# A change to a kernel

A Trainium2 kernel in Tile. Each change is traced through the code before it is run; then its result is given, and at the end why.

## The inputs

From the reference program:

~~~python
kernel_name = 'mk_xattn_ffn_d2_seqx_r4_43a457'
~~~

The reference program's inputs, by name, type and shape:

~~~text
x: float32 [16, 256, 256]
ctx_1024: float32 [16, 256, 256]
L0_xattn_igate_w: float32 [8, 768]
L0_xattn_igate_b: float32 [8]
L0_xattn_fgate_w: float32 [8, 768]
L0_xattn_fgate_b: float32 [8]
L0_xattn_ln_scale: float32 [256]
L0_ffn_gate_w: float32 [16, 256]
L0_ffn_Wg: float32 [16, 512, 256]
L0_ffn_Wu: float32 [16, 512, 256]
L0_ffn_Wd: float32 [16, 256, 512]
L0_ffn_Ws_g: float32 [512, 256]
L0_ffn_Ws_u: float32 [512, 256]
L0_ffn_Ws_d: float32 [256, 512]
L1_ffn_Wg: float32 [256, 8]
L1_ffn_bg: float32 [8]
L1_ffn_W1: float32 [8, 256, 1024]
L1_ffn_b1: float32 [8, 1024]
L1_ffn_W2: float32 [8, 1024, 256]
L1_ffn_b2: float32 [8, 256]
L1_ffn_gamma: float32 [256]
L1_ffn_beta: float32 [256]
~~~

## The kernel

This version passes the check below. Parts that the changes do not touch are left out, as marked.

~~~python
from contextlib import ExitStack
import concourse.bass as bass
import concourse.tile as tile
from concourse import mybir
from concourse.masks import make_identity
from concourse._compat import with_exitstack
# ... lines 7 to 12 stand in the diff
AX = mybir.AxisListType
PSUM = bass.MemoryType.PSUM
P = 128
B, S, D = 16, 256, 256
HB = B // 2
NT = B * S // P
NH, DH = 8, 32
E0, F0, CAP = 16, 512, 32
E1, H1 = 8, 1024
LN_EPS = 1e-5
CELL_EPS = 1e-6
BIG = 1e30
TT = 256
NJ = B * S * 2 // TT + E1 - 1
NU = B * S * 2 // TT + E1 // 2
NE = -((E1 * (TT - 1) - B * S) // TT)
RS = B * S
XROWS = E1 * RS + E1 * TT
INIT = 512
# ... lines 32 to 36 left out
PK = PK_B2 + D
LOWEST = -3e38
ENGINES = {getattr(mybir.EngineType, e) for e in ("PE", "Activation", "DVE", "SP")}
@with_exitstack
def xattn_ffn_kernel(ctx: ExitStack, tc: tile.TileContext, ins, out: bass.AP):
    nc = tc.nc
    x_d, ctx_d, ctxT_d = ins["x"], ins["ctx"], ins["ctxT"]
    const = ctx.enter_context(tc.tile_pool(name="const", bufs=1))
    stat = ctx.enter_context(tc.tile_pool(name="stat", bufs=2))
    xs = const.tile([P, NT, D], F32, name="xs")
# ... lines 47 to 49 left out
    ident = const.tile([P, P], F32, name="ident")
    make_identity(nc, ident)
    causal = const.tile([P, 3, P], F32, name="causal")
    nc.vector.memset(causal, 1.0)
    for k in (0, 2):
        nc.gpsimd.affine_select(
# ... lines 56 to 65 stand in the diff
                   allow_small_or_imprecise_dtypes=True)
    before_m = const.tile([P, P], F32, name="before_m")
    nc.vector.memset(before_m, 1.0)
    nc.gpsimd.affine_select(
        out=before_m, in_=before_m, pattern=[[1, P]], base=-1, channel_multiplier=-1,
        compare_op=ALU.is_ge, fill=0.0,
    )
    ones_m = const.tile([P, P], F32, name="ones_m")
    nc.vector.memset(ones_m, 1.0)
    idf = const.tile([P, NT], F32, name="idf")
    nc.gpsimd.iota(idf, pattern=[[P, NT]], base=0, channel_multiplier=1,
                   allow_small_or_imprecise_dtypes=True)
    dram = ctx.enter_context(tc.tile_pool(name="dram", bufs=1, space=DRAM))
# ... lines 79 to 96 left out
    def blank_rows(n, behind=None):
        for _ in range(n):
            store = next(blanks, None)
            if store is not None and behind is not None:
                tc.add_manual_dep(
                    store.ins, behind.ins.name,
                    mybir.DependencyInfo(mybir.DependencyClass.NoSync,
                                         mybir.DependencyReason.DATA),
                    reason="not before the loads of this batch",
                )
# ... lines 107 to 113 left out
    base = const.tile([P, 2], F32, name="base")
# ... lines 115 to 122 left out
    wg = const.tile([P, 2, E1], F32, name="wg1")
    bg = const.tile([P, E1], F32, name="bg1")
    nc.sync.dma_start(wg, ins["Wg1"].rearrange("(c p) e -> p c e", p=P))
    nc.sync.dma_start(bg, ins["bg"].partition_broadcast(P))
    gam = const.tile([P, D], F32, name="gam")
# ... lines 128 to 133 stand in the diff
        ve = stat.tile([P, n], F32, tag="rv_ve", name=f"{name}_ve", padded_shape=[P, NT])
        nc.vector.tensor_scalar(ve, var, eps, None, ALU.add)
        hi = stat.tile([P, n], I32, tag="rv_hi", name=f"{name}_hi", padded_shape=[P, NT])
        nc.vector.tensor_scalar(hi, ve.bitcast(I32), 1, None, ALU.logical_shift_right)
        if pool is None:
            r = stat.tile([P, n], F32, tag="rv_r", name=f"{name}_r", padded_shape=[P, NT])
        else:
            r = pool.tile([P, n], F32, tag=f"rv_{name[:2]}", name=f"{name}_r", bufs=4,
                          padded_shape=[P, 8])
        nc.vector.tensor_scalar(r.bitcast(I32), hi, -1.0, float(0x5F3759DF), ALU.mult, ALU.add)
        t = stat.tile([P, n], F32, tag="rv_t", name=f"{name}_t", padded_shape=[P, NT])
        for _ in range(3):
            nc.vector.scalar_tensor_tensor(t, r, -0.5, r, ALU.mult, ALU.mult)
            nc.vector.tensor_tensor(t, t, ve, ALU.mult)
            nc.vector.scalar_tensor_tensor(r, t, 1.5, r, ALU.add, ALU.mult)
        return r
    def stats(mv, i, src):
        st = stat.tile([P, 6], F32, tag="bnst", name="bnst", bufs=6)
        nc.vector.bn_stats(st, src)
        nc.vector.bn_aggr(mv[:, i, :], st)
    def new_mv(name):
        return stat.tile([P, NT, 2], F32, tag="mv", name=name)
# ... lines 156 to 178 stand in the diff
        nc.vector.memset(cneg, 0.0)
        nc.gpsimd.affine_select(
            out=cneg, in_=cneg, pattern=[[1, P]], base=0, channel_multiplier=-1,
            compare_op=ALU.is_ge, fill=-BIG,
# ... lines 183 to 185 left out
        nc.gpsimd.affine_select(
            out=bmk, in_=bmk, pattern=[[-DH, 4], [0, DH]], base=0, channel_multiplier=1,
            compare_op=ALU.is_ge, fill=0.0,
        )
        nc.gpsimd.affine_select(
# ... lines 191 to 222 stand in the diff
                    stats(mv1, i, xs[:, 8 * k + i, :])
                r1 = rsqrt_v(mv1[:, :, 1], 8, f"r1_{k}")
                nr1 = gp.tile([P, 8], F32, tag="nr1", name=f"nr1_{k}", bufs=2)
                nc.vector.scalar_tensor_tensor(nr1, mv1[:, :, 0], -1.0, r1, ALU.mult, ALU.mult)
                for b in range(4 * k, 4 * k + 4):
# ... lines 228 to 230 left out
                    nc.scalar.activation(q[:, 1, :], xs[:, 2 * b + 1, :], AF.Identity,
                                         bias=nr1[:, i + 1 : i + 2], scale=r1[:, i + 1 : i + 2])
                    pt = ps_t.tile([P, 2, S], F32, tag="pt", name=f"pt_{b}")
                    for c in range(2):
                        for th in range(2):
                            nc.tensor.transpose(
# ... lines 237 to 252 stand in the diff
            nc.scalar.activation(gs.rearrange("p b s -> p (b s)"),
                                 gps.rearrange("p k c -> p (k c)"), AF.Identity, bias=gb)
            g_d = dram.tile([2, P, S], F32, name="g_d")
            for j in range(4):
# ... lines 257 to 264 left out
            nc.sync.dma_start(ig, g_d[0])
            ef = gp.tile([P, S], F32, name="ef")
            nc.vector.scalar_tensor_tensor(ef, fg, -1.0, fg, ALU.mult, ALU.min)
            nc.scalar.activation(ef, ef, AF.Exp)
# ... lines 269 to 274 stand in the diff
            nc.vector.tensor_tensor(aa, ig, cs, ALU.subtract)
            Mx = gp.tile([P, S], F32, name="Mx")
# ... lines 277 to 299 stand in the diff
            for th in range(2):
                nc.tensor.transpose(pw[:, 1, th * P : (th + 1) * P], nm[:, th * P : (th + 1) * P],
                                    ident)
# ... lines 303 to 349 stand in the diff
                    bmk.rearrange("p j e -> p (j e)").unsqueeze(1).to_broadcast([P, 2, P]),
                    ALU.mult, ALU.mult,
                )
                zc = zcs[b % 2]
                for c in range(2):
                    nc.vector.scalar_tensor_tensor(
# ... lines 356 to 402 stand in the diff
                        if th:
                            for j in range(4):
                                rows = slice(DH * j, DH * (j + 1))
                                nc.tensor.matmul(hT[rows, c, cols], bd[:, c, rows], qg[:, c, :],
                                                 start=True, stop=False)
                        for j in range(4):
                            rows = slice(DH * j, DH * (j + 1))
# ... lines 410 to 513 stand in the diff
    hid = work.enter_context(tc.tile_pool(name="e_hid", bufs=2, reuse_waits="tile"))
# ... lines 515 to 537 stand in the diff
        for f in fns:
            m, f = f if isinstance(f, tuple) else (1, f)
            after(n, f, *args)
# ... lines 541 to 543 left out
        for fn, args in later.pop(now[0], []):
# ... lines 545 to 554 left out
    nc.sync.dma_start(wsg, ins["Ws_gT"].rearrange("(c p) f -> p c f", p=P))
    nc.sync.dma_start(wsu, ins["Ws_uT"].rearrange("(c p) f -> p c f", p=P))
    nc.sync.dma_start(wsd, ins["Ws_dT"].rearrange("(c p) d -> p c d", p=P))
# ... lines 558 to 585 stand in the diff
                nc.tensor.transpose(pt[:, k, :], h2[:, k, c * P : (c + 1) * P], ident)
            if c == 0:
                nc.scalar.copy(h2T_of(g)[:, c], pt)
            else:
                nc.vector.tensor_copy(h2T_of(g)[:, c], pt)
    def logits(g):
        if g % 4 == 0:
            lgs[g // 4] = ps_t.tile([P, 512], F32, tag="pt", name=f"lg_{g // 4}")
# ... lines 594 to 606 left out
        pl = ps_a.tile([P, 2, 2, 4, 32], F32, tag="pa", name=f"lt_{hb}")
# ... lines 608 to 640 left out
            ps = ps_a.tile([P, 2, P], F32, tag="pa", name=f"scT_{hb}", padded_shape=[P, 4, P])
# ... lines 642 to 658 left out
        for k, src in enumerate((ix, ch["w"])):
# ... lines 660 to 671 left out
        at = tp.tile([P, 2, E0], F32, tag="at", name=f"at_{hb}", bufs=1)
# ... lines 673 to 680 left out
        four = slice(4 * g, 4 * g + 4)
# ... lines 682 to 731 left out
        pt = ps_t.tile([P, 2, 2, P], F32, tag="pt", name=f"xt_{k}")
# ... lines 733 to 791 left out
    def fetch_1(p, at):
# ... lines 793 to 797 left out
        for b in (2 * p, 2 * p + 1):
            kT = cp.tile([P, 2, S], F32, tag="kT", name=f"kT_{b}", bufs=2)
            nc.sync.dma_start(kT, ctxT_d[b].rearrange("(c p) s -> p c s", p=P))
            at["kT"].append(kT)
    def stats_of(p, at, name):
        at["mv"] = mv = tp.tile([P, 4, 2], F32, tag=name, name=f"{name}_{p}")
        for k in range(4):
            stats(mv, k, xs[:, 4 * p + k, :])
# ... lines 806 to 812 stand in the diff
            nc.scalar.activation(outs[k], xs[:, 4 * p + k, :], AF.Identity,
                                 bias=nr[:, k : k + 1], scale=r[:, k : k + 1])
    def attend_3(p, at):
# ... lines 816 to 820 left out
            kk = ps_a.tile([P, 4, P], F32, tag="pa", name=f"kk_{b}")
# ... lines 822 to 831 left out
    def attend_4(p, at):
        for m in range(2):
            sm, q = at["sm"][m], at["q"][m]
            pp = ps_a.tile([P, 2, D], F32, tag="pa", name=f"pp_{2 * p + m}")
# ... lines 836 to 838 left out
            nc.vector.tensor_tensor(q, q, pp, ALU.add)
            two = slice(4 * p + 2 * m, 4 * p + 2 * m + 2)
            nc.vector.tensor_tensor(xs[:, two, :], xs[:, two, :], q, ALU.add)
# ... lines 842 to 848 stand in the diff
        normalized(p, at, [sts[k // 2][:, k % 2, 0, 0:D] for k in range(4)])
        for m in range(2):
            two = slice(4 * p + 2 * m, 4 * p + 2 * m + 2)
            in_turn(nc.gpsimd.tensor_copy(sts[m][:, :, :, D + 1],
                                          idf[:, two].unsqueeze(2).to_broadcast([P, 2, 2])))
# ... lines 854 to 856 left out
    def attend_8(p, at):
        sts = at["st"]
# ... lines 859 to 861 left out
            pt = ps_a.tile([P, 2, 2, P], F32, tag="pa", name=f"nt_{b}")
# ... lines 863 to 870 left out
        four = slice(4 * p, 4 * p + 4)
        nc.sync.dma_start(res_v[:, four, :], xs[:, four, :])
    def attend_9(p, at):
        lps = ps_a.tile([P, 4, E1], F32, tag="pa", name=f"lps_{p}", padded_shape=[P, 64, E1])
# ... lines 875 to 890 left out
        nc.scalar.activation(df, df, AF.Tanh, scale=0.5)
# ... lines 892 to 905 left out
                nc.vector.tensor_scalar(at["st"][m][:, :, k, D], df[:, 2 * m : 2 * m + 2], sign,
                                        1.0, ALU.mult, ALU.add)
    def attend_11(p, at):
        nonlocal run
        oh, ms, sts = at["oh"], at["ms"], at["st"]
        rk = ps_a.tile([P, 5, E1], F32, tag="pa", name=f"rk_{p}", padded_shape=[P, 64, E1])
# ... lines 912 to 956 left out
    def table(half):
# ... lines 958 to 968 left out
        tiles = tp.tile([P, E1], F32, name=f"tiles{half}", bufs=1)
        nc.vector.tensor_reduce(tiles, cmp, AX.X, ALU.add)
        step = tiles
        if not whole:
            nc.vector.tensor_tensor(tiles, tiles, done[:, 0:E1], ALU.subtract)
            step = tp.tile([P, E1], F32, name="step", bufs=1)
# ... lines 975 to 981 stand in the diff
                         padded_shape=[P, NJ - NE, E1])
        nc.vector.tensor_tensor(
            behind, upto.unsqueeze(1).to_broadcast([P, n, E1]),
            iota_s[:, 0:n].unsqueeze(2).to_broadcast([P, n, E1]), ALU.is_le,
# ... lines 986 to 1038 left out
        load = nc.sync.dma_start(x, xg_d[bass.ds(r, TT), :].rearrange("(h p) c -> p h c", p=P))
# ... lines 1040 to 1047 left out
        wb = wp.tile([P, PK - PK_B1], F32, tag="wb", name=f"wb_{j}", bufs=4)
        wts[k] = w1, w2, wb
        rows = bass.ds(e * P, P)
# ... lines 1051 to 1060 left out
        (w, _, wb), xT = wts[k], xTs.pop(k)
# ... lines 1062 to 1076 left out
        (_, w, wb), x = wts.pop(k), xs_of.pop(j)
# ... lines 1078 to 1103 left out
        group = group_of(j)
        at, j, n = ats[j], group[0], len(group)
        old = j < NE
        number, other = at[:, 0 : 2 * n, 0], at[:, 0 : 2 * n, 1]
        def new(name, shape=(), dt=F32):
# ... lines 1109 to 1111 left out
        step = new("step", (2 * E1,))
# ... lines 1113 to 1129 left out
        row, num, fin = (new(name, (), U32) for name in ("row", "num", "fin"))
# ... lines 1131 to 1140 left out
            sums_of[j] = sg.tile([P, 2, 2, D], F32, tag="st", name=f"sums_{j}")
        for c, src in enumerate((y_d, res_d)):
# ... lines 1143 to 1163 left out
        sums = sums_of[j]
# ... lines 1165 to 1171 left out
        sums, mv, r = sums_of.pop(j), mvs.pop(j), r5s.pop(j)
# ... lines 1173 to 1186 left out
        group = group_of(j)
# ... lines 1188 to 1219 left out
    def fetch(k, how):
        if k >= len(jobs):
            return
        if jobs[k][0] and jobs[k][1] >= known[0]:
            due.append((k, how))
        else:
            how[jobs[k][0]](k, *jobs[k][1:])
# ... lines 1227 to 1241 left out
    def job(k):
        nonlocal pending
        kind, args = jobs[k][0], jobs[k][1:]
# ... lines 1245 to 1252 left out
            fetch_w(k + 2)
        end_job()
        if k + 1 < 2 * E0:
            fetch_d(k + 1, *jobs[k + 1][1:])
# ... lines 1257 to 1270 stand in the diff
        if g < 3:
            after(3, enter_1, g + 5)
        after(4, logits, g + 4)
        shared(g)
# ... lines 1275 to 1293 left out
    more = nc.values_load(
        total[0:1, 0:1], min_val=0, max_val=NJ - NE,
        skip_runtime_bounds_check_because="the sum of at most NJ - NE tiles",
    )
# ... lines 1298 to 1341 left out
    feed, ins = {}, {}
# ... lines 1343 to 1345 left out
        ins[name] = nc.dram_tensor(f"in_{name}", v.shape, mybir.dt.from_np(v.dtype),
                                   kind="ExternalInput").ap()
# ... lines 1348 to 1352 left out
~~~

## The check

Each version is built for the chip and then run in the instruction-level simulator with its race detector on. The run must end, and the outputs must be finite and agree with the reference within bounds. A version can fail by a data race, a semaphore race, a deadlock, NaN or inf, wrong values, a read of memory that it has not written, or a refusal by the build. The simulator fills memory that was never written with NaN and refuses most reads of bytes that still belong to an earlier tile. Tile gives a tile its slot at its first write; tiles of one tag take their slots in the order in which the code first writes them, while other ready work may be reordered; a deadlock over slots is found when the kernel is built.

## Change 1, to the kernel above

~~~diff
--- before.py
+++ after.py
@@ -7,6 +7,7 @@
 F32 = mybir.dt.float32
 U32 = mybir.dt.uint32
 I32 = mybir.dt.int32
+BF16 = mybir.dt.bfloat16
 DRAM = bass.MemoryType.DRAM
 AF = mybir.ActivationFunctionType
 ALU = mybir.AluOpType
@@ -56,10 +57,8 @@
             out=causal[:, k, :], in_=causal[:, k, :], pattern=[[1, P]], base=0,
             channel_multiplier=-1, compare_op=ALU.is_ge, fill=0.0,
         )
-    ones = const.tile([P, S], F32, name="ones")
-    nc.vector.memset(ones, 1.0)
-    iota_s = const.tile([P, S], F32, name="iota_s")
-    nc.gpsimd.iota(iota_s, pattern=[[1, S]], base=0, channel_multiplier=0,
+    iota_s = const.tile([P, 64], F32, name="iota_s")
+    nc.gpsimd.iota(iota_s, pattern=[[1, 64]], base=0, channel_multiplier=0,
                    allow_small_or_imprecise_dtypes=True)
     iota_p = const.tile([P, 2], F32, name="iota_p")
     nc.gpsimd.iota(iota_p, pattern=[[P, 2]], base=0, channel_multiplier=1,
@@ -128,6 +127,8 @@
     bet = const.tile([P, D], F32, name="bet")
     nc.sync.dma_start(gam, ins["gamma"].partition_broadcast(P))
     nc.sync.dma_start(bet, ins["beta"].partition_broadcast(P))
+    lnsc = const.tile([P, D], F32, name="lnsc")
+    nc.sync.dma_start(lnsc, ins["ln_scale"].partition_broadcast(P))
     start = const.tile([P, E1], F32, name="start")
     nc.vector.tensor_scalar(start, iota_s[:, 0:E1], float(RS), None, ALU.mult)
     def rsqrt_v(var, n, name, pool=None, eps=LN_EPS):
@@ -156,23 +157,97 @@
     def normalize(dst, src, mv, r, i):
         nc.vector.tensor_scalar(dst, src, mv[:, i, 0:1], r[:, i : i + 1], ALU.subtract, ALU.mult)
     mv2 = new_mv("mv2")
+    keep = ctx.enter_context(tc.tile_pool(name="keep", bufs=1, reuse_waits="tile"))
+    sg = ctx.enter_context(tc.tile_pool(name="t_stage", bufs=6, reuse_waits="tile"))
+    h2_d = [dram.tile([HB * S, D], F32, name=f"h2_d{k}") for k in range(2)]
+    r2s, h2s, hhs = {}, {}, {}
+    front = []
+    def in_turn(*group):
+        for i in group:
+            for before in front:
+                tc.add_manual_dep(
+                    i.ins, before.ins.name,
+                    mybir.DependencyInfo(mybir.DependencyClass.NoSync,
+                                         mybir.DependencyReason.DATA),
+                    reason="the written order",
+                )
+        front[:] = group
+    def scaled(mv, name, pool):
+        n = mv.shape[1]
+        r = rsqrt_v(mv[:, :, 1], n, name, pool)
+        nr = pool.tile([P, n], F32, tag=f"n{name[:2]}", name=f"n{name}", bufs=4)
+        nc.vector.scalar_tensor_tensor(nr, mv[:, :, 0], -1.0, r, ALU.mult, ALU.mult)
+        return r, nr
+    def enter_0(k):
+        r2s[k] = scaled(mv2[:, 8 * k : 8 * k + 8, :], f"r2_{k}", keep)
+    def enter_1(g):
+        r, nr = r2s[g // 2]
+        h2s[g] = h2 = sg.tile([P, 4, D], F32, tag="st", name=f"h2_{g}")
+        for k in range(4):
+            i = 4 * g + k
+            nc.scalar.activation(h2[:, k, :], xs[:, i, :], AF.Identity,
+                                 bias=nr[:, i % 8 : i % 8 + 1], scale=r[:, i % 8 : i % 8 + 1])
+    def store_h2(g):
+        nc.sync.dma_start(
+            h2_d[g // 4][(g % 4) * 512 : (g % 4 + 1) * 512, :]
+            .rearrange("(k p) d -> p k d", p=P), h2s[g],
+        )
+    def scale_of(g):
+        hh, mvh = hhs[g]
+        hhs[g] = (hh, *scaled(mvh, f"rh_{g}", keep))
+    def layernorm(g, k):
+        hh, rh, nrh = hhs[g]
+        h = hh[k // 4][:, k % 4, :]
+        nc.scalar.activation(h, h, AF.Identity,
+                             bias=nrh[:, k : k + 1], scale=rh[:, k : k + 1])
+    def add_h(g, m):
+        h = hhs[g][0][m // 2][:, 2 * (m % 2) : 2 * (m % 2) + 2, :]
+        tok = slice(8 * g + 2 * m, 8 * g + 2 * m + 2)
+        in_turn(nc.gpsimd.tensor_tensor(
+            h, h, lnsc.unsqueeze(1).to_broadcast([P, 2, D]),
+            ALU.mult,
+        ))
+        in_turn(nc.gpsimd.tensor_tensor(xs[:, tok, :], xs[:, tok, :], h, ALU.add))
+    def stats_x(g, m):
+        for i in (8 * g + 2 * m, 8 * g + 2 * m + 1):
+            stats(mv2, i, xs[:, i, :])
+    extra = {}
+    def plan(i, place, fn, *args):
+        extra.setdefault((i, place), []).append((fn, args))
+    def extras(i, place):
+        for fn, args in extra.pop((i, place), []):
+            fn(*args)
+    for g in range(4):
+        i = 4 * g + 5
+        plan(i, 3, scale_of, g)
+        for m in range(4):
+            n = i + 1 + m // 2
+            for k in (2 * m, 2 * m + 1):
+                plan(n, 0 if k % 4 < 2 else k % 4 - 1, layernorm, g, k)
+            plan(n, 0 if m % 2 == 0 else 2, add_h, g, m)
+            plan(n + 1, 1 if m % 2 == 0 else 3, stats_x, g, m)
+        plan(i + (4 if g < 3 else 3), 3, enter_0, g)
+        if g < 2:
+            for k in range(2):
+                plan(i + 6 + k, 3, enter_1, 2 * g + k)
+                plan(i + 7 + k, 0, store_h2, 2 * g + k)
     with ExitStack() as ph:
         wide = ph.enter_context(tc.tile_pool(name="a_wide", bufs=1))
-        qT = wide.tile([P, 2, B, S], F32, name="qT")
-        ctxT = wide.tile([P, 2, B, S], F32, name="ctxT")
+        qTs = [wide.tile([P, 2, HB, S], F32, name="qT_0")]
+        La = wide.tile([P, B, 2, P], BF16, name="La")
+        Rm = [wide.tile([P, 2, 4, P], BF16, name=f"Rm_{th}") for th in range(2)]
+        qTs.append(wide.tile([P, 2, HB, S], F32, name="qT_1"))
+        def qT(b, n=1):
+            return qTs[b // HB][:, :, b % HB : b % HB + n, :]
         gw = wide.tile([P, 6, 2 * NH], F32, name="gw")
         gw4 = wide.tile([P, 4, 32], F32, name="gw4")
         gb = wide.tile([P, 1], F32, name="gb")
-        lnsc = wide.tile([P, D], F32, name="lnsc")
         nc.vector.memset(gb, 0.0)
         nc.vector.memset(gw4, 0.0)
         nc.sync.dma_start(gw, ins["gates_wT"].rearrange("(c p) g -> p c g", p=P))
         for j in range(4):
             nc.sync.dma_start(gb[32 * j : 32 * j + 2 * NH, :],
                               ins["gates_b"].rearrange("(g o) -> g o", o=1))
-        nc.sync.dma_start(lnsc, ins["ln_scale"].partition_broadcast(P))
-        for b in range(B):
-            nc.sync.dma_start(ctxT[:, :, b, :], ctxT_d[b].rearrange("(c p) s -> p c s", p=P))
         nc.vector.tensor_copy(gw4[:, 0:2, 0 : 2 * NH], gw[:, 0:2, :])
         nc.vector.tensor_tensor(gw4[:, 2:4, 0 : 2 * NH], gw[:, 2:4, :], gw[:, 4:6, :], ALU.add)
         cneg = wide.tile([P, P], F32, name="cneg")
@@ -191,32 +266,40 @@
             out=bmk, in_=bmk, pattern=[[DH, 4], [0, DH]], base=DH - 1, channel_multiplier=-1,
             compare_op=ALU.is_ge, fill=0.0,
         )
-        La = wide.tile([P, B, P], F32, name="La")
-        Rm = wide.tile([P, 4, P], F32, name="Rm")
-        nc.vector.memset(La, 1.0)
-        nc.vector.memset(Rm, 1.0)
-        for u in range(4):
-            rows = slice(32 * u, 32 * u + 32)
-            nc.gpsimd.affine_select(
-                out=La[rows], in_=La[rows], pattern=[[-1, B], [0, P]], base=-4,
-                channel_multiplier=1, compare_op=ALU.is_equal, fill=0.0,
-            )
-            nc.gpsimd.affine_select(
-                out=Rm[rows], in_=Rm[rows], pattern=[[-1, 4], [0, P]], base=0,
-                channel_multiplier=1, compare_op=ALU.is_equal, fill=0.0,
-            )
+        strips = ident.rearrange("p (h r) -> p h r", h=2)
+        ind2 = wide.tile([P, 2, B], F32, name="ind2")
+        ind = wide.tile([P, B], F32, name="ind")
+        nc.vector.tensor_reduce(ind2, strips[:, :, 12:60].rearrange("p h (i b) -> p h b i", i=3),
+                                AX.X, ALU.add)
+        nc.vector.tensor_tensor(ind, ind2[:, 0, :], ind2[:, 1, :], ALU.add)
+        nc.gpsimd.tensor_copy(La.rearrange("p b c t -> p b (c t)"),
+                              ind.unsqueeze(2).to_broadcast([P, B, 2 * P]))
+        jind = wide.tile([P, 2, 4], F32, name="jind")
+        nc.vector.tensor_reduce(jind, strips[:, :, 0:12].rearrange("p h (i j) -> p h j i", i=3),
+                                AX.X, ALU.add)
+        for th in range(2):
+            for c in range(2):
+                nc.gpsimd.tensor_copy(Rm[th][:, c],
+                                      jind[:, th, :].unsqueeze(2).to_broadcast([P, 4, P]))
+        idb = wide.tile([P, P], BF16, name="idb")
+        nc.vector.tensor_copy(idb, ident)
+        cn4 = wide.tile([P, 4, P], BF16, name="cn4")
+        nc.vector.tensor_copy(cn4, cneg.unsqueeze(1).to_broadcast([P, 4, P]))
         w1T = wide.tile([P, P], F32, name="w1T")
         nmT = wide.tile([P, 2, P], F32, name="nmT")
         sel = wide.tile([P, 4, 32], F32, name="sel")
         nc.vector.memset(sel, 0.0)
         for i in range(4):
             nc.vector.memset(sel[:, i, i : i + 1], 1.0)
-        gq = wide.tile([P, P], F32, name="gq")
+        gq_d = dram.tile([P, P], F32, name="gq_d")
         with ExitStack() as pg:
             gp = pg.enter_context(tc.tile_pool(name="g_sb", bufs=1))
             qp = pg.enter_context(tc.tile_pool(name="g_q", bufs=3))
             ps_t = pg.enter_context(tc.tile_pool(name="g_pst", bufs=3, space=PSUM))
             ps_g = pg.enter_context(tc.tile_pool(name="g_psg", bufs=1, space=PSUM))
+            ctxT = gp.tile([P, 2, B, S], F32, name="ctxT")
+            for b in range(B):
+                nc.sync.dma_start(ctxT[:, :, b, :], ctxT_d[b].rearrange("(c p) s -> p c s", p=P))
             for k in range(4):
                 mv1 = gp.tile([P, 8, 2], F32, tag="mv1", name=f"mv1_{k}", bufs=2)
                 for i in range(8):
@@ -237,16 +320,16 @@
                                 pt[:, c, th * P : (th + 1) * P], q[:, th, c * P : (c + 1) * P],
                                 ident,
                             )
-                    nc.scalar.copy(qT[:, :, b, :], pt)
+                    nc.scalar.copy(qT(b)[:, :, 0, :], pt)
             gps = ps_g.tile([P, 2, 512], F32, name="gps")
             for n in range(4):
-                src = (qT, ctxT)[n // 2]
                 for hf in range(2):
                     for j in range(4):
                         b = 4 * j + 2 * hf
                         nc.tensor.matmul(
                             gps[32 * j : 32 * j + 32, hf, :], gw4[:, n, :],
-                            src[:, n % 2, b : b + 2, :].rearrange("p b s -> p (b s)"),
+                            (ctxT[:, n % 2, b : b + 2, :] if n > 1 else qT(b, 2)[:, n])
+                            .rearrange("p b s -> p (b s)"),
                             start=(n == 0), stop=(n == 3),
                         )
             gs = gp.tile([P, 4, S], F32, name="gs")
@@ -269,6 +352,8 @@
             nc.scalar.activation(ef, ef, AF.Ln, bias=1.0)
             lf = gp.tile([P, S], F32, name="lf")
             nc.vector.scalar_tensor_tensor(lf, fg, 0.0, ef, ALU.min, ALU.subtract)
+            ones = gp.tile([P, S], F32, name="ones")
+            nc.vector.memset(ones, 1.0)
             cs = gp.tile([P, S], F32, name="cs")
             nc.vector.tensor_tensor_scan(cs, ones, lf, 0.0, ALU.mult, ALU.add)
             aa = gp.tile([P, S], F32, name="aa")
@@ -277,23 +362,34 @@
             nc.vector.tensor_tensor_scan(Mx, aa, aa, LOWEST, ALU.max, ALU.max)
             nM = gp.tile([P, S], F32, name="nM")
             nc.vector.tensor_scalar(nM, Mx, -1.0, None, ALU.mult)
-            a_d = dram.tile([2, P, S], F32, name="a_d")
-            nc.sync.dma_start(a_d[0], aa)
-            nc.sync.dma_start(a_d[1], nM)
-            for u in range(4):
-                nc.sync.dma_start(
-                    La[32 * u : 32 * u + 4, :, :],
-                    a_d[0].rearrange("(b c j) (h t) -> c h j b t", c=2, j=4, h=2)[u // 2, u % 2],
-                )
-                nc.sync.dma_start(
-                    Rm[32 * u + 4 : 32 * u + 4 + B, :, :],
-                    a_d[1].rearrange("(b c j) (h t) -> c h b j t", c=2, j=4, h=2)[u // 2, u % 2],
-                )
+            a_d = dram.tile([2, P, 3, S], BF16, name="a_d")
+            for k, v in enumerate((aa, nM)):
+                v3 = gp.tile([P, 3, S], BF16, name=f"v3_{k}")
+                rest = gp.tile([P, S], F32, name=f"rest_{k}")
+                nc.vector.tensor_copy(v3[:, 0, :], v)
+                nc.vector.tensor_tensor(rest, v, v3[:, 0, :], ALU.subtract)
+                nc.vector.tensor_copy(v3[:, 1, :], rest)
+                nc.vector.tensor_tensor(v3[:, 2, :], rest, v3[:, 1, :], ALU.subtract)
+                nc.sync.dma_start(a_d[k], v3)
+            for th in range(2):
+                for i in range(3):
+                    row = 64 * th + 4 * i
+                    nc.sync.dma_start(
+                        La[row : row + 4].rearrange("p b c t -> p (b c) t"),
+                        a_d[0].rearrange("(bc j) i (h t) -> h i j bc t", j=4, h=2)[th, i],
+                    )
+                    row = 64 * th + 12 + B * i
+                    nc.sync.dma_start(
+                        Rm[th][row : row + B].rearrange("p c j t -> p (c j) t"),
+                        a_d[1].rearrange("(b cj) i (h t) -> h i b cj t", cj=8, h=2)[th, i],
+                    )
             nm = gp.tile([P, S], F32, name="nm")
             nc.vector.tensor_tensor(nm, cs, Mx, ALU.add)
             w1 = gp.tile([P, P], F32, name="w1")
             nc.scalar.activation(w1, aa[:, 0:P], AF.Exp, bias=nM[:, P - 1 : P])
+            gq = gp.tile([P, P], F32, name="gq")
             nc.scalar.activation(gq, Mx[:, P:S], AF.Exp, bias=Mx[:, P - 1 : P], scale=-1.0)
+            nc.sync.dma_start(gq_d, gq)
             nc.scalar.activation(nm, nm, AF.Exp, scale=-1.0)
             pw = ps_t.tile([P, 2, S], F32, tag="pt", name="pw1")
             nc.tensor.transpose(pw[:, 0, 0:P], w1, ident)
@@ -303,47 +399,64 @@
             nc.vector.tensor_copy(w1T, pw[:, 0, 0:P])
             nc.vector.tensor_copy(nmT.rearrange("p t c -> p (t c)"), pw[:, 1, :])
         with ExitStack() as pa:
-            dp = pa.enter_context(tc.tile_pool(name="at_d", bufs=2))
-            cp = pa.enter_context(tc.tile_pool(name="at_c", bufs=3))
-            sp = pa.enter_context(tc.tile_pool(name="at_s", bufs=2))
-            hp = pa.enter_context(tc.tile_pool(name="at_h", bufs=3))
-            np_ = pa.enter_context(tc.tile_pool(name="at_n", bufs=2))
-            ps_a = pa.enter_context(tc.tile_pool(name="at_psa", bufs=2, space=PSUM))
+            pa.enter_context(tc.manual_schedule(engines=ENGINES))
+            dp = pa.enter_context(tc.tile_pool(name="at_d", bufs=3, reuse_waits="tile"))
+            cp = pa.enter_context(tc.tile_pool(name="at_c", bufs=4, reuse_waits="tile"))
+            sp = pa.enter_context(tc.tile_pool(name="at_s", bufs=2, reuse_waits="tile"))
+            np_ = pa.enter_context(tc.tile_pool(name="at_n", bufs=2, reuse_waits="tile"))
+            ps_r = pa.enter_context(tc.tile_pool(name="at_psr", bufs=1, space=PSUM))
             ps_q = pa.enter_context(tc.tile_pool(name="at_psq", bufs=2, space=PSUM))
-            ps_m = pa.enter_context(tc.tile_pool(name="at_psm", bufs=2, space=PSUM))
-            dts, cts, qks, hts, nss, cks, sts = {}, {}, {}, {}, {}, {}, {}
+            ps_h = pa.enter_context(tc.tile_pool(name="at_psh", bufs=1, space=PSUM))
+            ps_s = pa.enter_context(tc.tile_pool(name="at_pss", bufs=1, space=PSUM))
+            ps_f = pa.enter_context(tc.tile_pool(name="at_psf", bufs=1, space=PSUM))
+            kts, cks, qgs, vs, dts, sts, hts, nss, pds = ({} for _ in range(9))
             zcs = [wide.tile([P, 2, 4, 32], F32, name=f"zc_{k}") for k in range(2)]
             for zc in zcs:
                 nc.gpsimd.memset(zc, 0.0)
             def fetch(b):
-                ck = cp.tile([P, 2, D], F32, tag="ck", name=f"ck_{b}")
-                load = nc.sync.dma_start(ck, ctx_d[b].rearrange("(t p) d -> p t d", p=P))
-                cks[b] = ck
-                if b > 1:
-                    blank_rows(4, load)
-            def state(b):
+                cks[b] = ck = cp.tile([P, 2, D], F32, tag="ck", name=f"ck_{b}")
+                nc.sync.dma_start(ck, ctx_d[b].rearrange("(t p) d -> p t d", p=P))
+                qgs[b] = gb_ = cp.tile([P, 2, P], F32, tag="gb", name=f"gb_{b}", bufs=3)
+                four = gq_d[b * NH : (b + 1) * NH, :].rearrange("(c j) s -> j c s", c=2)
+                for j in range(4):
+                    nc.sync.dma_start(gb_[DH * j : DH * (j + 1)],
+                                      four[j].unsqueeze(0).to_broadcast([DH, 2, P]))
+                kts[b] = kt = cp.tile([P, 2, S], F32, tag="kt", name=f"kt_{b}", bufs=3)
+                nc.sync.dma_start(kt, ctxT_d[b].rearrange("(c p) s -> p c s", p=P))
+            def prepare(b):
                 ck, pairs = cks[b], slice(b * NH, (b + 1) * NH)
-                v1 = sp.tile([P, 2, P + 4], F32, tag="v1", name=f"v1_{b}")
+                vs[b] = v1 = sp.tile([P, 2, P + 4], F32, tag="v1", name=f"v1_{b}")
                 wb = w1T[:, pairs].rearrange("p (c j) -> p c j", c=2)
                 for c in range(2):
-                    nc.gpsimd.tensor_tensor(
+                    in_turn(nc.gpsimd.tensor_tensor(
                         v1[:, c, 0:P].rearrange("p (j e) -> p j e", e=DH),
                         ck[:, 0, c * P : (c + 1) * P].rearrange("p (j e) -> p j e", e=DH),
                         wb[:, c, :].unsqueeze(2).to_broadcast([P, 4, DH]), ALU.mult,
-                    )
-                nc.gpsimd.tensor_copy(v1[:, :, P : P + 4], wb)
-                st = ps_m.tile([P, 2, 256], F32, tag="m", name=f"st_{b}")
+                    ))
+                in_turn(nc.gpsimd.tensor_copy(v1[:, :, P : P + 4], wb))
+                qg = qgs[b]
+                in_turn(nc.gpsimd.tensor_tensor(qg, qT(b)[:, :, 0, P:S], qg, ALU.mult))
+            def decay(b, u):
+                if u == 0:
+                    dts[b] = dp.tile([P, 4, 4, P], F32, tag="dt", name=f"dt_{b}")
+                ar = ps_r.tile([P, 4, P], F32, tag="ar", name=f"ar_{b}_{u}")
+                arr = ar.rearrange("p j s -> p (j s)")
+                nc.tensor.matmul(arr, idb, cn4.rearrange("p j s -> p (j s)"), start=True,
+                                 stop=False)
+                nc.tensor.matmul(arr, La[:, b, u // 2, :],
+                                 Rm[u % 2][:, u // 2].rearrange("p j s -> p (j s)"),
+                                 start=False, stop=True)
+                nc.scalar.activation(dts[b][:, u], ar, AF.Exp)
+            def state(b):
+                bank = ps_s.tile([P, 512], F32, tag="s", name=f"st_{b}")
+                nss[b - 1] = bank[:, 3 * P : 4 * P]
+                if b == B:
+                    return
+                st = bank[:, 0 : 2 * P + 8].rearrange("p (c e) -> p c e", c=2)
+                ck, v1 = cks[b], vs.pop(b)
                 for c in range(2):
-                    nc.tensor.matmul(st[:, c, 0 : P + 4], ck[:, 0, c * P : (c + 1) * P],
-                                     v1[:, c, :], start=True, stop=True)
-                gbc = ps_m.tile([P, 2, 256], F32, tag="m", name=f"gbc_{b}")
-                for c in range(2):
-                    for j in range(4):
-                        h = b * NH + 4 * c + j
-                        nc.tensor.matmul(
-                            gbc[DH * j : DH * (j + 1), c, 0:P],
-                            ident[:, h : h + 1].to_broadcast([P, DH]), gq, start=True, stop=True,
-                        )
+                    nc.tensor.matmul(st[:, c, :], ck[:, 0, c * P : (c + 1) * P], v1[:, c, :],
+                                     start=True, stop=True)
                 bd = sp.tile([P, 2, P], F32, tag="bd", name=f"bd_{b}")
                 nc.vector.scalar_tensor_tensor(
                     bd, st[:, :, 0:P], DH ** -0.5,
@@ -356,47 +469,22 @@
                         zc[:, c, :, 2 * c + 1], st[:, c, P : P + 4], DH ** -0.5, bmk[:, :, 0],
                         ALU.mult, ALU.mult,
                     )
-                qg = sp.tile([P, 2, P], F32, tag="qg", name=f"qg_{b}")
-                nc.vector.tensor_tensor(qg, qT[:, :, b, P:S], gbc[:, :, 0:P], ALU.mult)
-                sts[b] = bd, zc, qg
-            def decay(b, u):
-                if u == 0:
-                    dts[b] = dp.tile([P, 4, 4, P], F32, tag="dt", name=f"dt_{b}")
-                rows = slice(32 * u, 32 * u + 4 + B)
-                ar = ps_a.tile([P, 4, P], F32, tag="ar", name=f"ar_{b}_{u}")
-                nc.tensor.matmul(ar.rearrange("p j s -> p (j s)"), La[rows, b, :],
-                                 Rm[rows].rearrange("p j s -> p (j s)"), start=True, stop=True)
-                nc.vector.tensor_tensor(
-                    dts[b][:, :, u, :], ar, cneg.unsqueeze(1).to_broadcast([P, 4, P]), ALU.min
-                )
-                if u == 3:
-                    for p in range(2):
-                        nc.scalar.activation(dts[b][:, 2 * p : 2 * p + 2],
-                                             dts[b][:, 2 * p : 2 * p + 2], AF.Exp)
-            def scores(b):
-                for p in range(2):
-                    qk = ps_q.tile([P, 2, 4, P], F32, tag="qk", name=f"qk_{b}_{p}")
-                    for u in range(4):
-                        c, cols = u // 2, slice((u % 2) * P, (u % 2 + 1) * P)
-                        for j in range(2):
-                            rows = slice(DH * (2 * p + j), DH * (2 * p + j + 1))
-                            nc.tensor.matmul(qk[:, j, u, :], ctxT[rows, c, b, cols],
-                                             qT[rows, c, b, cols], start=True, stop=True)
-                    qks[b, p] = qk
-            def weigh(b):
-                ct = dp.tile([P, 4, 4, P], F32, tag="ct", name=f"ct_{b}")
-                for p in range(2):
-                    two = slice(2 * p, 2 * p + 2)
-                    nc.vector.scalar_tensor_tensor(
-                        ct[:, two].rearrange("p j u s -> p (j u s)"),
-                        qks.pop((b, p)).rearrange("p j u s -> p (j u s)"), DH ** -0.5,
-                        dts[b][:, two].rearrange("p j u s -> p (j u s)"), ALU.mult, ALU.mult,
-                    )
-                cts[b] = ct
+                sts[b] = bd, zc
+            def scores(b, c):
+                qk = ps_q.tile([P, 2, 4, P], F32, tag="qk", name=f"qk_{b}_{c}")
+                kt = kts[b] if c == 0 else kts.pop(b)
+                for th in range(2):
+                    cols = slice(th * P, (th + 1) * P)
+                    for j in range(4):
+                        rows = slice(DH * j, DH * (j + 1))
+                        nc.tensor.matmul(qk[:, th, j, :], kt[rows, c, cols],
+                                         qT(b)[rows, c, 0, cols], start=True, stop=True)
+                ct = dts[b][:, 2 * c : 2 * c + 2].rearrange("p u j s -> p (u j s)")
+                nc.vector.scalar_tensor_tensor(ct, qk.rearrange("p u j s -> p (u j s)"),
+                                               DH ** -0.5, ct, ALU.mult, ALU.mult)
             def values(b):
-                ct, ck = cts.pop(b), cks.pop(b)
-                bd, zc, qg = sts.pop(b)
-                hT = ps_m.tile([P, 2, S], F32, tag="m", name=f"hT_{b}")
+                ct, ck, bd, qg = dts[b], cks.pop(b), sts[b][0], qgs[b]
+                hT = ps_h.tile([P, 2, S], F32, tag="h", name=f"hT_{b}")
                 for c in range(2):
                     for th in range(2):
                         cols = slice(th * P, (th + 1) * P)
@@ -410,104 +498,89 @@
                             nc.tensor.matmul(
                                 hT[rows, c, cols],
                                 ck[:, th, c * P + DH * j : c * P + DH * (j + 1)],
-                                ct[:, j, 2 * c + th, :], start=(th == 0), stop=True,
+                                ct[:, 2 * c + th, j, :], start=(th == 0), stop=True,
                             )
-                hs = hp.tile([P, 2, S], F32, tag="hs", name=f"hs_{b}")
+                hts[b] = hs = sp.tile([P, 2, S], F32, tag="hs", name=f"hs_{b}")
                 nc.scalar.copy(hs, hT)
-                hts[b] = hs
-                ns = ps_m.tile([P, P], F32, tag="m", name=f"ns_{b}", padded_shape=[P, 512])
+            def sums(b):
+                ct, zc, qg, ns = dts.pop(b), sts.pop(b)[1], qgs.pop(b), nss.pop(b)
                 for i in range(6):
                     for j in range(4):
                         rows = slice(DH * j, DH * (j + 1))
                         if i < 4:
-                            lhs, rhs = sel[:, i, :], ct[:, j, i, :]
+                            lhs, rhs = sel[:, i, :], ct[:, i, j, :]
                         else:
                             lhs, rhs = zc[:, i - 4, j, :], qg[:, i - 4, :]
                         nc.tensor.matmul(ns[rows, :], lhs, rhs, start=(i == 0), stop=(i == 5))
-                nb = hp.tile([P, P], F32, tag="nb", name=f"nb_{b}")
+                nss[b] = nb = sp.tile([P, P], F32, tag="nb", name=f"nb_{b}")
                 nc.scalar.copy(nb, ns)
-                nss[b] = nb
-            hhs = {}
-            def finish(b):
-                g = b // 4
-                pt = ps_m.tile([P, 2, 2, P], F32, tag="m", name=f"ht_{b}")
+            def turn_back(b):
+                pd = ps_h.tile([P, 4, 32], F32, tag="h", name=f"pd_{b}", padded_shape=[P, 16, 32])
+                nc.tensor.transpose(pd.rearrange("p j i -> p (j i)"), nss.pop(b), ident)
+                pt = ps_f.tile([P, 2, 2, P], F32, tag="f", name=f"ht_{b}")
+                hs = hts.pop(b)
                 for th in range(2):
                     for c in range(2):
-                        nc.tensor.transpose(pt[:, th, c, :], hts[b][:, c, th * P : (th + 1) * P],
+                        nc.tensor.transpose(pt[:, th, c, :], hs[:, c, th * P : (th + 1) * P],
                                             ident)
-                pd = ps_m.tile([P, 4, 32], F32, tag="m", name=f"pd_{b}", padded_shape=[P, 16, 32])
-                nc.tensor.transpose(pd.rearrange("p j i -> p (j i)"), nss.pop(b), ident)
-                sums = pd[:, :, 0:4].rearrange("p j (c t) -> p t c j", c=2)
+                part = pd[:, :, 0:4].rearrange("p j (c t) -> p t c j", c=2)
                 nmb = nmT[:, :, b * NH : (b + 1) * NH].rearrange("p t (c j) -> p t c j", c=2)
                 den = np_.tile([P, 2, 2, 4], F32, tag="den", name=f"den_{b}")
                 for th in range(2):
-                    nc.vector.tensor_tensor(den[:, th], sums[:, th], nmb[:, th], ALU.max)
-                    nc.vector.scalar_tensor_tensor(den[:, th], sums[:, th], -1.0, den[:, th],
+                    nc.vector.tensor_tensor(den[:, th], part[:, th], nmb[:, th], ALU.max)
+                    nc.vector.scalar_tensor_tensor(den[:, th], part[:, th], -1.0, den[:, th],
                                                    ALU.mult, ALU.max)
                 nc.vector.tensor_scalar(den, den, CELL_EPS, None, ALU.add)
                 nc.vector.reciprocal(den, den)
-                if b % 4 == 0:
-                    hhs[g] = (np_.tile([P, 8, D], F32, tag="hh", name=f"hh_{g}"),
-                              np_.tile([P, 8, 2], F32, tag="mvh", name=f"mvh_{g}"))
-                hh, mvh = hhs[g]
-                i = 2 * (b % 4)
+                pds[b] = pt, den
+            def divide(b):
+                g, i = b // 4, 2 * (b % 4)
+                if i == 0:
+                    hhs[g] = ([sg.tile([P, 4, D], F32, tag="st", name=f"hh_{g}_{k}")
+                               for k in range(2)],
+                              keep.tile([P, 8, 2], F32, tag="mvh", name=f"mvh_{g}", bufs=2))
+                hh, mvh = hhs[g][0][i // 4], hhs[g][1]
+                pt, den = pds.pop(b)
                 nc.vector.tensor_tensor(
-                    hh[:, i : i + 2, :].rearrange("p t (h e) -> p t h e", e=DH),
+                    hh[:, i % 4 : i % 4 + 2, :].rearrange("p t (h e) -> p t h e", e=DH),
                     pt.rearrange("p t c (j e) -> p t (c j) e", e=DH),
                     den.rearrange("p t c j -> p t (c j)").unsqueeze(3).to_broadcast([P, 2, NH, DH]),
                     ALU.mult,
                 )
                 for k in (i, i + 1):
-                    stats(mvh, k, hh[:, k, :])
-                if b % 4 < 3:
-                    return
-                rh = rsqrt_v(mvh[:, :, 1], 8, f"rh_{g}")
-                nrh = np_.tile([P, 8], F32, tag="nrh", name=f"nrh_{g}")
-                nc.vector.scalar_tensor_tensor(nrh, mvh[:, :, 0], -1.0, rh, ALU.mult, ALU.mult)
-                for bb in range(4):
-                    two = slice(2 * bb, 2 * bb + 2)
-                    tok = slice(8 * g + 2 * bb, 8 * g + 2 * bb + 2)
-                    for k in (2 * bb, 2 * bb + 1):
-                        nc.scalar.activation(hh[:, k, :], hh[:, k, :], AF.Identity,
-                                             bias=nrh[:, k : k + 1], scale=rh[:, k : k + 1])
-                    nc.gpsimd.tensor_tensor(
-                        hh[:, two, :], hh[:, two, :], lnsc.unsqueeze(1).to_broadcast([P, 2, D]),
-                        ALU.mult,
-                    )
-                    nc.gpsimd.tensor_tensor(xs[:, tok, :], xs[:, tok, :], hh[:, two, :], ALU.add)
-                    for k in (0, 1):
-                        i = 8 * g + 2 * bb + k
-                        stats(mv2, i, xs[:, i, :])
+                    stats(mvh, k, hh[:, k % 4, :])
+            def step(i):
+                def at(b, fn, *args):
+                    if 0 <= b < B:
+                        fn(b, *args)
+                at(i + 4, fetch)
+                if i > 0:
+                    blank_rows(4)
+                at(i + 2, prepare)
+                at(i + 2, decay, 0)
+                if 0 <= i + 1 <= B:
+                    state(i + 1)
+                at(i + 2, decay, 1)
+                at(i, values)
+                extras(i, 0)
+                at(i + 2, decay, 2)
+                at(i + 1, scores, 0)
+                extras(i, 1)
+                at(i - 1, turn_back)
+                at(i + 2, decay, 3)
+                extras(i, 2)
+                at(i + 1, scores, 1)
+                at(i, sums)
+                at(i - 1, divide)
+                extras(i, 3)
             fetch(0)
             fetch(1)
-            state(0)
-            for u in range(4):
-                decay(0, u)
-            scores(0)
-            for b in range(B):
-                more = b + 1 < B
-                if b + 2 < B:
-                    fetch(b + 2)
-                if more:
-                    decay(b + 1, 0)
-                    decay(b + 1, 1)
-                weigh(b)
-                if more:
-                    scores(b + 1)
-                    decay(b + 1, 2)
-                    decay(b + 1, 3)
-                values(b)
-                if more:
-                    state(b + 1)
-                if b >= 1:
-                    finish(b - 1)
-            finish(B - 1)
-    h2_d = [dram.tile([HB * S, D], F32, name=f"h2_d{k}") for k in range(2)]
+            for i in range(-2, B + 1):
+                step(i)
     x2_d = [dram.tile([HB * S, D], F32, name=f"x2_d{k}") for k in range(2)]
     res_v = res_d[0 : B * S, :].rearrange("(n p) d -> p n d", p=P)
     work = ctx.enter_context(ExitStack())
     work.enter_context(tc.manual_schedule(engines=ENGINES))
-    keep = work.enter_context(tc.tile_pool(name="keep", bufs=1, reuse_waits="tile"))
     big = work.enter_context(tc.tile_pool(name="big", bufs=7, reuse_waits="tile"))
     wp = work.enter_context(tc.tile_pool(name="e_w", bufs=2, reuse_waits="tile"))
     xp = work.enter_context(tc.tile_pool(name="e_x", bufs=5, reuse_waits="tile"))
@@ -515,23 +588,11 @@
     cp = work.enter_context(tc.tile_pool(name="l_ctx", bufs=3, reuse_waits="tile"))
     qp = work.enter_context(tc.tile_pool(name="l_q", bufs=4, reuse_waits="tile"))
     tp = work.enter_context(tc.tile_pool(name="t_tmp", bufs=2, reuse_waits="tile"))
-    sg = work.enter_context(tc.tile_pool(name="t_stage", bufs=6, reuse_waits="tile"))
+    ps_a = work.enter_context(tc.tile_pool(name="psa", bufs=2, space=PSUM, reuse_waits="tile"))
+    ps_m = work.enter_context(tc.tile_pool(name="psm", bufs=3, space=PSUM, reuse_waits="tile"))
     ps_t = work.enter_context(tc.tile_pool(name="pst", bufs=1, space=PSUM, reuse_waits="tile"))
-    ps_m = work.enter_context(tc.tile_pool(name="psm", bufs=3, space=PSUM, reuse_waits="tile"))
     ps_o = work.enter_context(tc.tile_pool(name="pso", bufs=2, space=PSUM, reuse_waits="tile"))
-    ps_a = work.enter_context(tc.tile_pool(name="psa", bufs=2, space=PSUM, reuse_waits="tile"))
     now, later = [0], {}
-    front = []
-    def in_turn(*group):
-        for i in group:
-            for before in front:
-                tc.add_manual_dep(
-                    i.ins, before.ins.name,
-                    mybir.DependencyInfo(mybir.DependencyClass.NoSync,
-                                         mybir.DependencyReason.DATA),
-                    reason="the written order",
-                )
-        front[:] = group
     def after(n, fn, *args):
         later.setdefault(now[0] + n, []).append((fn, args))
     def steps(n, fns, *args):
@@ -558,28 +619,11 @@
     h2Ts += [new_h2T(2), new_h2T(3)]
     def h2T_of(g):
         return h2Ts[g // 2][:, g % 2]
-    def scaled(mv, name, pool=None):
-        n = mv.shape[1]
-        r = rsqrt_v(mv[:, :, 1], n, name, pool or tp)
-        nr = (pool or tp).tile([P, n], F32, tag=f"n{name[:2]}", name=f"n{name}", bufs=4)
-        nc.vector.scalar_tensor_tensor(nr, mv[:, :, 0], -1.0, r, ALU.mult, ALU.mult)
-        return r, nr
-    r2s, h2s, lgs = {}, {}, {}
-    def enter_1(g):
-        if g % 2 == 0:
-            r2s[g // 2] = scaled(mv2[:, 4 * g : 4 * g + 8, :], f"r2_{g // 2}", keep)
-        r, nr = r2s[g // 2]
-        h2s[g] = h2 = sg.tile([P, 4, D], F32, tag="st", name=f"h2_{g}")
-        for k in range(4):
-            i = 4 * g + k
-            nc.scalar.activation(h2[:, k, :], xs[:, i, :], AF.Identity,
-                                 bias=nr[:, i % 8 : i % 8 + 1], scale=r[:, i % 8 : i % 8 + 1])
+    lgs = {}
     def enter_2(g):
+        if g >= 4:
+            store_h2(g)
         h2 = h2s.pop(g)
-        nc.sync.dma_start(
-            h2_d[g // 4][(g % 4) * 512 : (g % 4 + 1) * 512, :]
-            .rearrange("(k p) d -> p k d", p=P), h2,
-        )
         for c in range(2):
             pt = ps_a.tile([P, 4, P], F32, tag="pa", name=f"h2t_{g}_{c}")
             for k in range(4):
@@ -806,7 +850,7 @@
     def attend_1(p, at):
         stats_of(p, at, "mv3")
     def attend_2(p, at):
-        at["r"] = scaled(at["mv"], f"r3_{p}")
+        at["r"] = scaled(at["mv"], f"r3_{p}", tp)
     def normalized(p, at, outs):
         r, nr = at["r"]
         for k in range(4):
@@ -842,7 +886,7 @@
     def attend_5(p, at):
         stats_of(p, at, "mv4")
     def attend_6(p, at):
-        at["r"] = scaled(at["mv"], f"r4_{p}")
+        at["r"] = scaled(at["mv"], f"r4_{p}", tp)
     def attend_7(p, at):
         at["st"] = sts = [sg.tile([P, 2, 2, XW], F32, tag="st", name=f"st_{2 * p + m}")
                           for m in range(2)]
@@ -975,7 +1019,7 @@
             nc.vector.tensor_tensor(step, tiles, done[:, 0:E1], ALU.add)
             nc.vector.tensor_tensor(step, step, done[:, 1 : E1 + 1], ALU.subtract)
         upto = tp.tile([P, E1], F32, name=f"upto{half}", bufs=1)
-        nc.vector.tensor_tensor_scan(upto, ones[:, 0:E1], tiles, 0.0, ALU.mult, ALU.add)
+        nc.vector.tensor_tensor_scan(upto, ones_m[:, 0:E1], tiles, 0.0, ALU.mult, ALU.add)
         if not whole:
             nc.vector.tensor_copy(total, upto[:, E1 - 1 : E1])
         behind = tp.tile([P, n, E1], F32, tag="behind", name=f"behind{half}", bufs=1,
@@ -1257,14 +1301,13 @@
         if k + 2 >= 2 * E0:
             fetch_w(k + 2)
         pending = k, ht
-    enter_1(0)
-    enter_1(1)
     for g in range(4):
         enter_2(g)
-        if g < 3:
-            enter_1(g + 2)
         if g:
             logits(g - 1)
+        for place in range(4):
+            extras(B + 1 + g, place)
+    enter_1(4)
     after(1, logits, 3)
     for g in range(4):
         after(2, enter_2, g + 4)
~~~

### Trace

1. The hunks, in order.
- `BF16` added; `ones` leaves `const`; `iota_s` shrinks to 64 columns; `lnsc` moves to `const`.
- New early pools `keep`, `sg` (tag `st`, 6 slots); the `extra` plan for `scale_of`, `layernorm`, `add_h`, `stats_x`, `enter_0`, `enter_1`, `store_h2`.
- `qT` splits in two; `La`, `Rm` become bf16, filled from `ind`, `jind`; new `idb`, `cn4`, `gq_d`; `ctxT` moves to `gp`.
- `aa`, `nM` split into three bf16 parts through `a_d`.
- Attention: manual schedule; PSUM pools `ps_r` 1, `ps_q` 2, `ps_h` 1, `ps_s` 1, `ps_f` 1; new `fetch`, `prepare`, `decay`, `state`, `scores`, `sums`, `turn_back`, `divide`, `step`.
- Later phase: PSUM pools reordered, `enter_2` stores for g >= 4, `ones_m` in the scan, `extras` in the opening loop.

2. `scores` and PSUM banks. `qk` was `[P, 2, 4, P]` indexed `qk[:, j, u, :]`; it is now indexed `qk[:, th, j, :]`. One bank holds 512 fp32, which is `4 * P`, so the first index selects the bank. The operands are `kt[rows, c, cols]` and `qT(b)[rows, c, 0, cols]` with `rows = slice(DH * j, DH * (j + 1))`, K = 32.
- b=0, c=0, th=0: j=0 rows 0-31 writes bank A columns 0-127; j=1 rows 32-63 writes bank A columns 128-255; j=2 rows 64-95 bank A 256-383; j=3 rows 96-127 bank A 384-511.
- th=1 repeats this in bank B. The middle trip (b=8) and the last (b=15, c=1) have the same pattern.
- Each output spans M = 128 partitions, all four quadrants.

3. What did the old code do here? For p=0 the order was u=0: j=0 rows 0-31 to bank A, j=1 rows 32-63 to bank B; u=1 the same. Each row tile owned one bank of the tile. The new loop puts four different row tiles, back to back, into one bank.

4. Is that ordered? The four matmuls are consecutive on TensorE with nothing between them; they write disjoint columns, so no data dependency links them. The Trainium skill, TensorE: Matmul & The Clock Gate, states that small-K matmuls whose operands sit in distinct 32-row groups run concurrently, a few nanoseconds apart. The Trainium skill, PSUM — Partial Sum Buffer, states that different row tiles may not access one bank at the same time, that software must synchronise them, and that two such writes into one bank and quadrant raise the collision error at four or more columns; these write 128. Tile gives two TensorE instructions queue order only, which does not cover row tiles. The printed `scores` has no separate tile per row tile and no added wait. First call: `at(i + 1, scores, 0)` at i=-1, batch 0. This is a bank conflict on every schedule.

5. What comes before it: the selector rows. `strips[p, h, r]` is 1 where p = 64h + r. `ind[p, b]` is 1 at p = 64h + 12 + 16i + b; `jind[p, h, j]` is 1 at p = 64h + 4i + j. `La` is fully written by the copy, then rows 64th + 4i + j receive part i of `aa`. `Rm[th]` rows 64th + 12 + 16i + b receive part i of `nM`. In `decay`, `La[:, b, u // 2]` times `Rm[u % 2][:, u // 2]`: rows of the other half meet zeros in `Rm[th]`, rows 60-63 and 124-127 are zero on both sides. The sum is aa[t] + nM[s] for c = u // 2, th = u % 2, the old mapping. Values are finite: `Mx` is a max over finite `aa`.

6. The mask. `idb` times `cn4` puts 0 or -1e30 in `ar` with `start=True`; the second matmul adds. `Exp` gives 0 under the mask. Unmasked entries have aa[t] - Mx[s] <= 0, so dropping the `min` changes nothing. Both are K = 128 matmuls in one bank. bf16 operands with a three-part split lose little; whether the builder objects to the bf16 outputs of `tensor_tensor` is not decided by the printed lines, and these are not accumulations.

7. DMA shapes. `La[row : row + 4]` as `[4, 32, 128]` against `j bc t` = `[4, 32, 128]`; `Rm` `[16, 8, 128]` against `b cj t`. Dtypes are bf16 on both sides, so no cast on the sync queue. `gb_` takes `four[j]` broadcast over 32 partitions, shape `[32, 2, 128]`; `gq_d` is written in the gate phase first.

8. PSUM count in attention: `ar` 1 bank, `qk` 2 x 2, `h` 1, `s` 1, `f` 1: 8 of 8. Later phase: 2 + 3 + 1 + 2 = 8.

9. Shared bank `s`. `state(i+1)` writes columns 0-263 with `start=True`; `sums(i)` later in the same step writes columns 384-511, starting each quadrant j at i == 0. The `st` groups are single matmuls, finished before the bits are cleared. `state(0)` leaves `nss[-1]` unused; `state(16)` gives the bank first written by `sums(15)`. All K = 128.

10. Single slot `h`. In step i: `hT_i` is written and copied to `hs`, then `pd_{i-1}` is written and read by the `den` operations, before `hT_{i+1}`. `ht_{i-1}` is released by `divide` in the same step. No cycle.

11. SBUF slots. `ck` lives from step b-4 to `values` at step b with 4 slots; `fetch(b+4)` at the head of step b waits on the SP queue for `values(b)`, which needs no later SP instruction. `dt` lives steps b-2 to b: 3 live, 3 slots. `gb` (3 slots): `gb_{b+3}` is fetched at step b-1 and needs `sums(b)` in step b. SP stalls across that; `values(b)` and `sums(b)` use loads issued earlier. `prepare(b+3)` at step b+1 follows. `kt_{b+3}`, fetched at step b-1, waits for `scores(b, 1)` in step b-1. These stall but close.

12. Tag `st`, 6 slots. `hh_g` is first written at steps 4g+1 and 4g+3, released by `add_h` at 4g+6 and 4g+7. `h2_0`, `h2_1` arrive at steps 11, 12 and `h2_2`, `h2_3` at 15, 16, all held until `enter_2`. At step 15: `h2_0`, `h2_1`, `hh_3_0`, `hh_3_1`, with `hh_2_1` freed at place 2, then `h2_2`; step 16 adds `h2_3`: six. `enter_1(4)` follows `enter_2(0..3)`. It fits.

13. Plan order. g=3: `scale_of` (17,3), `layernorm` and `add_h` at 18 and 19, `stats_x` up to (20,3), then `enter_0` at (20,3), planned after it. The later loop runs `extras` 17 to 20. `zcs[b % 2]`: `state(i+1)` writes the other buffer from the one `sums(i)` reads. `blank_rows(4)` runs 16 times against 14 before; `next(blanks, None)` absorbs that. The uses of `iota_s` beyond those printed are left out; the printed ones need 8 and at most 39 columns.

14. Weighing. The values, slots and bank counts close. The one fault is step 4: four row tiles writing one PSUM bank unsynchronised, met at `scores(0, 0)` and in every batch after. A build refusal over space or precision would come earlier but no printed line shows one. The forecast is a PSUM bank conflict reported as a data race.

Verdict before the run: it fails with a data race (chance of passing: 22 in 100).

### Result

The version failed with a data race.

~~~text
PsumBankConflict: PSUM bank conflict (core 0): PE WRITE(qk_0_0_767) and the earlier PE WRITE(qk_0_0_767) both use PSUM bank 1, partitions 0-31, and nothing orders them: the earlier instruction is PE instruction #130 and engine PE is only synchronized with PE instructions through #125. PSUM collision: two Tensor Engine matmuls from different row tiles (stationary operands at SBUF partitions 0 and 32, tiling mode 32x128) write the same PSUM bank quadrant (partitions 0-127 and 0-127) without ordering. The PE array runs different row tiles of one tiling mode concurrently; on trn2 this is NRT error 1004 (PSUM_COLLISION) at 4 or more fp32 columns per matmul and silently wrong sums at 1-2 columns.
Prior Instruction I-768 :  PE Matmult wait:S[DMAHW1_49]>=144 out=[dt.float32@qk_0_0_767_set:[[1024, 128], [1, 128]]] in=[dt.float32@qT_0_147_set:[[4096, 32], [1, 128]], dt.float32@kt_0_691_set:[[512, 32], [1, 128]]] start_tensor_calc=True stop_tensor_calc=True tile_size=(32, 128) tile_position=(0, 0) 
Current Instruction I-769 :  PE Matmult out=[dt.float32@qk_0_0_767_set+128:[[1024, 128], [1, 128]]] in=[dt.float32@qT_0_147_set+131072:[[4096, 32], [1, 128]], dt.float32@kt_0_691_set+16384:[[512, 32], [1, 128]]] start_tensor_calc=True stop_tensor_calc=True tile_size=(32, 128) tile_position=(32, 0) 
~~~

## Trying a fix

Step 4 found this. Instructions I-768 and I-769 are its j=0 and j=1 writes at th=0 to `qk_0_0`, row tiles (0, 0) and (32, 0), both in bank 1. The repair tried gives each row tile its own bank within the two banks of `qk`.

~~~diff
--- before.py
+++ after.py
@@ -471,16 +471,17 @@
                     )
                 sts[b] = bd, zc
-            def scores(b, c):
-                qk = ps_q.tile([P, 2, 4, P], F32, tag="qk", name=f"qk_{b}_{c}")
-                kt = kts[b] if c == 0 else kts.pop(b)
-                for th in range(2):
-                    cols = slice(th * P, (th + 1) * P)
-                    for j in range(4):
-                        rows = slice(DH * j, DH * (j + 1))
-                        nc.tensor.matmul(qk[:, th, j, :], kt[rows, c, cols],
+            def scores(b, p):
+                qk = ps_q.tile([P, 2, 4, P], F32, tag="qk", name=f"qk_{b}_{p}")
+                kt = kts[b] if p == 0 else kts.pop(b)
+                for u in range(4):
+                    c, cols = u // 2, slice((u % 2) * P, (u % 2 + 1) * P)
+                    for j in range(2):
+                        rows = slice(DH * (2 * p + j), DH * (2 * p + j + 1))
+                        nc.tensor.matmul(qk[:, j, u, :], kt[rows, c, cols],
                                          qT(b)[rows, c, 0, cols], start=True, stop=True)
-                ct = dts[b][:, 2 * c : 2 * c + 2].rearrange("p u j s -> p (u j s)")
-                nc.vector.scalar_tensor_tensor(ct, qk.rearrange("p u j s -> p (u j s)"),
-                                               DH ** -0.5, ct, ALU.mult, ALU.mult)
+                for j in range(2):
+                    ct = dts[b][:, :, 2 * p + j, :]
+                    nc.vector.scalar_tensor_tensor(ct, qk[:, j], DH ** -0.5, ct,
+                                                   ALU.mult, ALU.mult)
             def values(b):
                 ct, ck, bd, qg = dts[b], cks.pop(b), sts[b][0], qgs[b]
~~~

Each call now takes two heads, and `qk[:, j]` is one bank written by one row tile only. A slot is reused after both vector reads, which orders the next row tile. All four `decay` calls of batch i + 1 ran one step earlier, so `dts` is complete. The bank count stays 8 of 8. Other printed attention matmuls contract over 128 rows. The remaining risk is a later race or wrong value that this early stop hid. Chance of passing: 75 in 100.

The patched version passed the check.

The run confirms that with j choosing both the row tile and the bank through `qk[:, j, u, :]` the conflict is gone, and the check found no second fault behind it; the patched version was not run on a chip. It is a cure, with no added wait. The try's "two heads" is wrong: a call takes two 32-row slices, and with both values of c these hold four of the eight heads, as many as a call took before. It gives up the change's split of `scores` by c, and one vector instruction over 1024 columns becomes two over 512. The other printed matmuls of the attention phase show no such slip.

## Why change 1 failed

The rule stands in the Trainium skill, PSUM — Partial Sum Buffer: different row tiles may not write one PSUM bank at the same time, and software must order them, since queue order on TensorE does not. Before the change `qk[:, j, u, :]` protected these lines, because j chose both the row tile and the bank. A chip would be harmed: the same page reports error 1004 from four fp32 columns per matmul, and these write 128.

The trace in hindsight. Steps 2 and 4 decided it, down to `scores(0, 0)`. "All K = 128" in step 9 holds, since `ck`, `sel` and `zc` span 128 partitions. Step 13 rested on left-out uses of `iota_s` and the unseen `blanks`. The first run reached the simulator, which settles the build doubts of steps 6 and 14 and the slot deadlocks weighed in steps 10 to 12. The pass of the patched version bears out the values of steps 5 to 7, which the early stop had left untested.

To carry over. When a change touches matmuls with K below 128 or the layout of the PSUM tile that they write, work out which index selects the bank, and check that matmuls from different row tiles of one tiling mode land in different banks or quadrants or are ordered by a wait or an explicit drain.
